# A change to a kernel

A Trainium2 kernel in raw Bass. Each change is traced through the code before it is run; then its result is given, and at the end why.

## The inputs

From the reference program:

~~~python
kernel_name = 'mk_gnn_resnorm_d4_gnn_r32_4c6b42'
~~~

The reference program's inputs, by name, type and shape:

~~~text
x: float32 [3125, 256]
src: int32 [50000]
dst: int32 [50000]
edge_type_3: int32 [50000]
edge_weight: float32 [50000]
L0_gnn_W: float32 [256, 256]
L0_gnn_b: float32 [256]
L0_gnn_mag_w: float32 [1, 256]
L0_gnn_mag_b: float32 [1]
L0_gnn_attn_w: float32 [1, 512]
L1_gnn_Win: float32 [256, 256]
L1_gnn_b_in: float32 [256]
L1_gnn_Wq: float32 [3, 256, 256]
L1_gnn_bq: float32 [3, 256]
L1_gnn_Wk: float32 [3, 256, 256]
L1_gnn_bk: float32 [3, 256]
L1_gnn_Wv: float32 [3, 256, 256]
L1_gnn_bv: float32 [3, 256]
L1_gnn_Eemb: float32 [3, 3, 256]
L1_gnn_Wo: float32 [3, 256, 256]
L1_gnn_bo: float32 [3, 256]
L1_gnn_ln_g: float32 [3, 256]
L1_gnn_ln_b: float32 [3, 256]
L1_gnn_W1: float32 [256, 256]
L1_gnn_b1: float32 [256]
L1_gnn_W2: float32 [256, 256]
L1_gnn_b2: float32 [256]
L2_gnn_W: float32 [256, 256]
L2_gnn_att_src: float32 [8, 32]
L2_gnn_att_dst: float32 [8, 32]
L2_gnn_bias: float32 [256]
L2_gnn_gamma: float32 [256]
L2_gnn_beta: float32 [256]
~~~

## The kernel

This version passes the check below. Parts that the changes do not touch are left out, as marked.

~~~python
from contextlib import ExitStack, contextmanager
import concourse.bass as bass
from concourse import mybir
ALU = mybir.AluOpType
ACT = mybir.ActivationFunctionType
AX = mybir.AxisListType
F32 = mybir.dt.float32
BF16 = mybir.dt.bfloat16
I32 = mybir.dt.int32
P = 128
N, D, E = 3125, 256, 50000
NT = -(-N // P)
NP = NT * P
LASTN = N - (NT - 1) * P
RT = 392
BT = 4
KEYPAD = NP - 1
LO = 64
NBS = 16
SB = NP // NBS
TS = 592
QB = 4
NQ = TS // QB
NBD = 32
DB = NP // NBD
TD = 496
GT = 16
RING, ROWS, LAG = 11, 8, 6
HROW, SPLITS = D + 12, 3
# ... lines 30 to 34 left out
CS = 64
HS, HL = CS // 2, 5
CB = 4
# ... lines 38 to 53 left out
    def link(ins):
        count[0] += 1
        ins.then_inc(sem, 1)
        eng.wait_ge(sem, count[0])
    return link
def constants(nc, K, dram):
    with phase(nc, "const", "iota memset chain load eye last") as (block, s):
        @block.gpsimd
        def _(pool):
# ... lines 63 to 74 left out
            pool.affine_select(out=K["ident"][:, :], in_=K["ident"][:, :], compare_op=ALU.not_equal, fill=1.0,
                               base=0, pattern=[[-1, P]], channel_multiplier=1).then_inc(s["eye"], 1)
            pool.affine_select(out=K["earlier"][:, :], in_=K["earlier"][:, :], compare_op=ALU.is_gt, fill=0.0,
                               base=0, pattern=[[-1, P]], channel_multiplier=1).then_inc(s["eye"], 1)
            pool.affine_select(out=K["later"][:, :], in_=K["later"][:, :], compare_op=ALU.is_gt, fill=0.0,
                               base=0, pattern=[[1, P]], channel_multiplier=-1).then_inc(s["eye"], 1)
        @block.sync
        def _(sp):
# ... lines 83 to 88 left out
            full = E // RT
# ... lines 90 to 99 left out
            dve.tensor_copy(K["row"][:, :], K["i_row"][:, :]).then_inc(s["chain"], 1)
# ... lines 101 to 105 left out
    def link(ins):
        count[0] += 1
        assert count[0] <= per
        ins.then_inc(sem, 1)
        eng.wait_ge(sem, i * per + count[0])
    return link
def sort_prepare(dve, K, B, s):
    W, T, SB, TG, full = B["W"], B["T"], B["SB"], B["TG"], [P, RT]
    i_t, blk, place, placei, rawrec, padrec, here, run = (B[n] for n in
                                                          ("i_t", "blk", "place", "placei", "rawrec", "padrec", "here", "run"))
    cnt, til, til_i, tcol, bt, bti, junk, ps_o, ps_n = (B[n] for n in
                                                        ("cnt", "til", "til_i", "tcol", "bt", "bti", "junk", "ps_o", "ps_n"))
    link = linker(dve, s["chain"])
# ... lines 119 to 147 left out
        link(dve.scalar_tensor_tensor(out=junk[:, g % 2, :], in0=til[:, 1, :], scalar=tcol[:, g:g + 1],
                                      in1=K["ones"][:, 0:1].broadcast_to([P, SB]), op0=ALU.is_le, op1=ALU.mult,
                                      accum_out=bt[:, g:g + 1]))
# ... lines 151 to 188 left out
def scatter(pool, rec, placei, rawrec, sc, top=None):
# ... lines 190 to 201 left out
    for q in range(2):
        pool.wait_ge(sc[q], 128 * ((RT // 8 + 1 - q) // 2))
def sort_tables(nc, K, tag, T, W, rec, oth, kl, trow, pairs, mtab=None, ohtab=None):
    TG, NQ, FULL = -(-T // P), T // QB, T // P
    with ExitStack() as ctx:
        def sb(name, shape, dt=F32):
            return ctx.enter_context(nc.sbuf_tensor(f"{tag}_{name}", shape, dt))
# ... lines 209 to 214 left out
        with phase(nc, tag + "c", "load kl turned cp kb st0 st1 done rowf") as (block, s):
            st = [s["st0"], s["st1"]]
            @block.sync
            def _(sp):
                sp.dma_start(recs[:, :, :].rearrange("p j c -> p (j c)"),
                             rec.rearrange("(p j) c -> p (j c)", p=P)).then_inc(s["load"], 16)
# ... lines 221 to 230 left out
                else:
                    for n in range(W + 1):
# ... lines 233 to 235 left out
                        sp.dma_start(ohtab[n:n + 1, FULL * P * P:T * P].rearrange("a (t e) -> (a t) e", e=P),
                                     ohr[0:T - FULL * P, n % 2, FULL, :]).then_inc(st[n % 2], 16)
# ... lines 238 to 240 left out
            def _(dve):
                if mtab is None:
                    four = trow[:, :].rearrange("p (a b) -> p a b", b=4)
                    dve.tensor_scalar(pairs[:, :], four[:, :, 3], 8, None, ALU.logical_shift_left).then_inc(s["rowf"], 1)
                    for u in (2, 1, 0):
                        dve.wait_ge(s["rowf"], 5 - 2 * u)
                        dve.tensor_tensor(pairs[:, :], pairs[:, :], four[:, :, u], ALU.bitwise_or).then_inc(s["rowf"], 1)
# ... lines 248 to 264 left out
                for g in range(TG):
                    w = min(P, T - g * P)
                    dve.wait_ge(s["turned"], g + 1)
# ... lines 268 to 271 left out
                if mtab is not None:
                    for g in range(TG):
                        w = min(P, T - g * P)
                        ins = dve.tensor_tensor(kb[0:w, 0, g, :], kT[0:w, g, :], kT[0:w, g, :], ALU.mult)
                    ins.then_inc(s["kb"], 1)
                else:
                    for n in range(W + 1):
                        if n >= 2:
                            dve.wait_ge(st[n % 2], 32 * (n // 2))
                        dve.tensor_scalar(ohr[:, n % 2, :, :], kT[:, :, :], float(n) if n < W else 0.0, None,
                                          ALU.is_equal if n < W else ALU.is_lt).then_inc(s["kb"], 1)
            @block.tensor
            def _(pe):
                pe.wait_ge(s["kl"], 1)
                for g in range(TG):
                    w = min(P, T - g * P)
                    pe.transpose(ps_k[g][0:w, :], kl[:, g * P:g * P + w], K["ident"][:, :]).then_inc(s["turned"], 1)
def type_counts(nc, K, cnttab):
    NH, W3, NB, full = NP // LO, TYPES * LO, RT // BT, [P, RT]
    with ExitStack() as ctx:
        def sb(name, shape, dt=F32):
            return ctx.enter_context(nc.sbuf_tensor(f"tc_{name}", shape, dt))
# ... lines 294 to 298 left out
        with phase(nc, "tc", "chain hot cnt hist st") as (block, s):
            @block.vector
            def _(dve):
# ... lines 302 to 308 left out
                with dve.Fori(0, NB // 2) as i:
                    for par in range(2):
                        j = i * (2 * BT) + par * BT
                        dve.wait_ge(s["cnt"], i * 2 + par + 1)
                        dve.tensor_tensor(oh_hi[:, par], K["row"][:, 0:NH].unsqueeze(1).broadcast_to([P, BT, NH]),
                                          hi[:, bass.ds(j, BT)].unsqueeze(2).broadcast_to([P, BT, NH]),
                                          ALU.is_equal).then_inc(s["hot"], 1)
                        dve.tensor_tensor(oh_lo[:, par], K["row"][:, 0:W3].unsqueeze(1).broadcast_to([P, BT, W3]),
                                          tlo[:, bass.ds(j, BT)].unsqueeze(2).broadcast_to([P, BT, W3]),
                                          ALU.is_equal).then_inc(s["hot"], 1)
# ... lines 319 to 321 left out
            def _(pe):
                pe.sem_inc(s["cnt"], 2)
                pe.matmul(ps_h[0:NH, 0:W3], K["zero"][:, 0:NH], K["zero"][:, 0:W3], start=True, stop=False,
                          skip_group_check=True)
                with pe.Fori(0, NB // 2) as i:
                    for par in range(2):
                        pe.wait_ge(s["hot"], i * 4 + par * 2 + 2)
# ... lines 329 to 338 left out
def rotation_place(dve, K, B, s):
    rec, none, place, act_f, a, b, c, half_pi, tot, nbi, nbf, placei, batches = (B[n] for n in "rec none place act_f a b c half_pi tot nbi nbf placei batches".split())
    link = linker(dve, s["chain"])
# ... lines 342 to 346 left out
    link(dve.scalar_tensor_tensor(out=b[:, :], in0=a[:, :], scalar=-PI2_A, in1=K["raw_w"][:, :],
                                  op0=ALU.mult, op1=ALU.add))
    link(dve.scalar_tensor_tensor(out=a[:, :], in0=a[:, :], scalar=-PI2_B, in1=b[:, :],
                                  op0=ALU.mult, op1=ALU.add))
# ... lines 351 to 357 left out
    link(dve.scalar_tensor_tensor(out=rec[:, :, 2], in0=b[:, :], scalar=-2.0, in1=b[:, :],
                                  op0=ALU.mult, op1=ALU.mult))
    link(dve.scalar_tensor_tensor(out=rec[:, :, 3], in0=b[:, :], scalar=2.0, in1=c[:, :],
                                  op0=ALU.mult, op1=ALU.mult))
    link(dve.tensor_tensor(a[:, :], rec[:, :, 0], rec[:, :, 1], ALU.min))
# ... lines 363 to 365 left out
    dve.tensor_copy(tot[:, 0:1], place[:, RT - 1:RT]).then_inc(s["pads"], 1)
    dve.wait_ge(s["mm"], 1)
    link(dve.tensor_scalar(place[:, :], place[:, :], B["ps_y"][:, 0:1], -1.0 - 2.0 * P * RT, ALU.add, ALU.add))
    link(dve.tensor_tensor(place[:, :], place[:, :], act_f[:, :], ALU.mult))
    link(dve.tensor_scalar(place[:, :], place[:, :], 2.0 * P * RT, None, ALU.add))
    dve.tensor_copy(placei[:, :], place[:, :]).then_inc(s["placed"], 1)
    link(dve.tensor_scalar(nbi[:, 0:1], B["ps_y"][0:1, 1:2], float(2 * CS * CB - 1), None, ALU.add))
    link(dve.tensor_scalar(nbi[:, 1:2], nbi[:, 0:1], (2 * CS * CB).bit_length() - 1, None, ALU.logical_shift_right))
    link(dve.tensor_copy(nbf[:, 0:1], nbi[:, 1:2]))
    link(dve.tensor_scalar(nbf[:, 1:2], nbf[:, 0:1], 1.0, None, ALU.max))
    link(dve.tensor_copy(batches[:, :], nbf[:, 1:2]))
    dve.sem_inc(s["nb"], 1)
def rotation_angles(act, K, B, s):
    a, b, c, half_pi = (B[n] for n in "a b c half_pi".split())
    act.wait_ge(s["sin"], 1)
    act.activation(b[:, :], a[:, :], ACT.Sin, scale=0.5).then_inc(s["sins"], 1)
    act.wait_ge(s["sin"], 2)
    act.activation(c[:, :], c[:, :], ACT.Sin, bias=half_pi[:, 0:1], scale=-0.5).then_inc(s["sins"], 1)
def rotation_count(pe, K, B, s):
    tot, ps_y = (B[n] for n in "tot ps_y".split())
    pe.wait_ge(s["pads"], 2)
    pe.matmul(ps_y[:, 0:1], K["later"][:, :], tot[:, 0:1], start=True, stop=True, skip_group_check=True)
    pe.matmul(ps_y[:, 1:2], K["ones"][:, :], tot[:, 0:1], start=True, stop=True,
              skip_group_check=True).then_inc(s["mm"], 1)
def rotation_blank(sp, K, B, s):
    none, c, steps = (B[n] for n in "none c steps".split())
    sp.wait_ge(s["pads"], 1)
    for half in range(2):
        sp.dma_start(steps[0:P * RT].rearrange("(p h j) c -> p h (j c)", p=P, h=2)[:, half, :],
                     none[:, :, :].rearrange("p j c -> p (j c)")).then_inc(s["padst"], 16)
# ... lines 396 to 416 stand in the diff
    link(dve.tensor_scalar(kc[:, 2:3], kc[:, 0:1], HL, 1, ALU.logical_shift_right, ALU.bitwise_and))
    link(dve.tensor_copy(rc[:, 0:1], kc[:, 2:3]))
# ... lines 419 to 441 stand in the diff
        I, J, C1, SN = (rec2[:, :, q] for q in range(4))
        link(dve.tensor_tensor(w[:, 0, :], J, I, ALU.subtract))
        link(dve.scalar_tensor_tensor(out=w[:, 1, :], in0=w[:, 0, :], scalar=rc[:, 0:1], in1=I,
                                      op0=ALU.mult, op1=ALU.add))
        link(dve.scalar_tensor_tensor(out=w[:, 2, :], in0=w[:, 0, :], scalar=rc[:, 0:1], in1=J,
                                      op0=ALU.mult, op1=ALU.subtract))
        link(dve.tensor_scalar(oth[:, :], w[:, 2, :], -1.0, float(D - 1), ALU.mult, ALU.min))
        link(dve.tensor_scalar(own[:, h, :], w[:, 1, :], float(D - 1), None, ALU.min))
        link(dve.tensor_scalar(w[:, 3, :], w[:, 0, :], 0.0, rc[:, 0:1], ALU.not_equal, ALU.max))
        link(dve.scalar_tensor_tensor(out=w[:, 4, :], in0=w[:, 1, :], scalar=float(D), in1=w[:, 3, :],
                                      op0=ALU.is_lt, op1=ALU.mult))
        link(dve.tensor_tensor(alpha[:, :], w[:, 4, :], C1, ALU.mult))
        link(dve.scalar_tensor_tensor(out=beta[:, :], in0=SN, scalar=rc[:, 1:2], in1=w[:, 4, :],
# ... lines 455 to 485 stand in the diff
    dve.sem_inc(s["free"], 1)
# ... lines 487 to 546 stand in the diff
        pe.wait_ge(s["ms"], k * CB + c + 1)
# ... lines 548 to 559 stand in the diff
    n = pe.value_load(batches[0:1, 0:1], min_val=1, max_val=NCB // 2)
    pe.wait_ge(s["init"], 1)
    both = M[:, :, :].rearrange("p q n -> p (q n)")
    pe.matmul(ps_m[:, :, :].rearrange("p q n -> p (q n)"), K["ident"][:, :], both, start=True, stop=True,
# ... lines 564 to 604 stand in the diff
                    mm = pe.matmul(ps_R[c // 2][:, c % 2, q, :], Bm[:, h, c, q * P:(q + 1) * P], TF[:, c, :],
                                   start=True, stop=True, skip_group_check=True)
# ... lines 607 to 635 stand in the diff
            ins.then_inc(s["rs"], 1)
    for c in range(CB):
        kept(n * 2, c)
def rotation_fetch(sp, K, B, s):
    rec2, batches, steps = (B[n] for n in "rec2 batches steps".split())
    def fetch(b):
        sp.wait_ge(s["free"], b + 1)
        for g in range(2):
            for r in range(2):
                at = g * CS + r * HS
                sp.dma_start(rec2[at:at + HS, :, :],
                             steps[bass.ds(b * (CS * CB), CS * CB), :].rearrange("(c g k) f -> g k c f", g=2, k=HS)[g]
                             ).then_inc(s["rec"], 16)
    sp.wait_ge(s["nb"], 1)
    n = sp.value_load(batches[0:1, 0:1], min_val=1, max_val=NCB // 2)
    sp.wait_ge(s["listed"], 1)
    fetch(0)
    with sp.Fori(0, n) as i:
        for h in range(2):
            fetch(i * 2 + h + 1)
def order_and_rotate(nc, K, by_target, by_source, steps, batches, M):
    with ExitStack() as ctx:
        def sb(name, shape, dt=F32):
# ... lines 659 to 677 stand in the diff
        sorts = []
        for i, given in enumerate((by_target, by_source)):
            W, T = given["W"], given["T"]
            SB, TG = NP // W, -(-T // P)
            q = given["tag"]
            sorts.append(dict(
                given, **temps, SB=SB, TG=TG, placei=sb(q + "placei", full, I32), rawrec=sb(q + "rawrec", [P, RT, 2], I32),
                padrec=sb(q + "padrec", [P, T, 2], I32), cnt=sb(q + "cnt", [P, SB]), til=sb(q + "til", [P, 4, SB]),
# ... lines 686 to 694 stand in the diff
        with phase(nc, "or", names, K["marks"]) as (block, s):
            sems = [{n: s[f"{q['tag']}_{n}"] for n in each.split()} for q in sorts]
            sc = K["marks"]
# ... lines 698 to 704 stand in the diff
                pool.wait_ge(s["placed"], 1)
                scatter(pool, steps, B["placei"], B["rec"], sc[0:2], P * RT - 1)
                pool.sem_inc(s["listed"], 1)
                for q, t, pair in zip(sorts, sems, (sc[2:4], sc[4:6])):
                    pool.wait_ge(t["padst"], 16)
                    pool.wait_ge(t["placed"], 1)
                    scatter(pool, q["rec"], q["placei"], q["rawrec"], pair)
            @block.sync
            def _(sp):
                rotation_blank(sp, K, B, s)
                for q, t in zip(sorts, sems):
                    sort_store(sp, q, t)
                rotation_fetch(sp, K, B, s)
                for t in sems:
                    sp.wait_ge(t["row"], 16)
            @block.vector
            def _(dve):
                rotation_place(dve, K, B, s)
                for q, t in zip(sorts, sems):
                    sort_prepare(dve, K, q, t)
# ... lines 725 to 736 left out
def segment_sums(nc, tag, K, H, W, htab, adtab, estab, blocks, quads, ohtab, oth, kl, accT, selftab):
    HC = max(1, H // 4)
    H4 = H // HC
    M = H4 * NBD
# ... lines 741 to 747 left out
    with ExitStack() as ctx:
        def sb(name, shape, dt=F32):
            return ctx.enter_context(nc.sbuf_tensor(f"{tag}_{name}", shape, dt))
        def pb(name, shape):
            return ctx.enter_context(nc.psum_tensor(f"{tag}_{name}", shape, F32))
# ... lines 753 to 761 left out
        own, far = sb("own", [P, H]), sb("far", [P, 2])
        adp = sb("adp", [P, SPLITS, HC, TD], BF16) if S2 > 1 else None
        with ExitStack() as cp:
# ... lines 765 to 770 left out
            with phase(nc, tag + "p", "bt load bto adb esb mm cp btx consts") as (block, s):
# ... lines 772 to 781 left out
                def _(dve):
# ... lines 783 to 786 left out
                    dve.tensor_reduce(sel[:, :], K["ident"][:, :].rearrange("p (h n) -> p n h", n=NBD), AX.X,
                                      ALU.add).then_inc(s["btx"], 1)
                    link(dve.tensor_reduce(quad4[:, :], K["ident"][:, :].rearrange("p (h n) -> p h n", n=NBD), AX.X, ALU.add))
                    dve.wait_ge(s["btx"], 4)
                    dve.tensor_copy(quad[:, :].rearrange("p (h n) -> p h n", n=NBD),
                                    quad4[:, :].unsqueeze(2).broadcast_to([P, 4, NBD])).then_inc(s["btx"], 1)
                    link(dve.tensor_reduce(own[96:128, :], K["ident"][96:128, ROW0:ROW0 + SPLITS * H]
                                           .rearrange("p (s h) -> p h s", h=H), AX.X, ALU.add))
                    link(dve.tensor_scalar(far[:, 0:1], K["ident"][:, PAD:PAD + 1], -FAR, None, ALU.mult))
                    link(dve.tensor_scalar(far[:, 1:2], K["ident"][:, PAD:PAD + 1], FAR, None, ALU.mult))
# ... lines 797 to 807 left out
                    dve.tensor_scalar(bto[:, :], btx[0:DB, 1:1 + TD], K["col"][0:DB, :], None, ALU.is_equal).then_inc(s["bto"], 1)
# ... lines 809 to 829 left out
                def _(act):
                    for c in range(HC if estab is not None else 0):
                        act.wait_ge(s["mm"], HC + c + 1)
                        act.activation(est[0:M, c, :], ps_p[HC + c][0:M, 0:TD], ACT.Copy).then_inc(s["esb"], 1)
        cm = ctx.enter_context(ExitStack())
        sm = lambda name, shape, dt=F32: cm.enter_context(nc.sbuf_tensor(f"{tag}_{name}", shape, dt))
        pm = lambda name, shape: cm.enter_context(nc.psum_tensor(f"{tag}_{name}", shape, F32))
# ... lines 837 to 839 left out
        R = sm("R", [P, 2, GT, C], BF16)
# ... lines 841 to 845 left out
        B = sm("B", [P, 2, SPLITS, S2, HC, GT], BF16)
# ... lines 847 to 856 left out
        ps_y = pm("psy", [P, 3, NBD])
        with ExitStack() as rs:
            rings = [rs.enter_context(nc.semaphore(f"{tag}_ring{r}")) for r in range(RING)]
            names = ("zero clear turn row ctl peak group A adst drop keep spread sel R scale D dc lx dx exd hot E agg take grow "
                     + " ".join(f"oh{r}" for r in range(ROWS)))
            with phase(nc, tag + "m", names, rings) as (block, s):
# ... lines 863 to 891 left out
                def _(act):
                    act.wait_ge(s["zero"], 1)
                    for g in range(2 if S2 > 1 else 0):
                        act.activation(B[0:M, g, :, 0], adp[0:M, :, :, g * GT:(g + 1) * GT],
                                       ACT.Copy).then_inc(s["adst"], 1)
                    for st in range(STEPS):
# ... lines 898 to 903 left out
                        if st % PER == 1 and st >= PER + 1 and st // PER - 1 < NG:
# ... lines 905 to 908 left out
                            for lo, hi in ((0, 64), (64, 96)):
                                ins = act.activation(R[lo:hi, g % 2].rearrange("p t (q h) -> p h q t", h=H4),
# ... lines 911 to 935 left out
                def _(pe):
# ... lines 937 to 942 left out
                    for st in range(STEPS):
                        c, b = st - LAG, st - 1
                        if st < NBT:
# ... lines 946 to 948 left out
                            for u in range(4):
                                tr = pe.matmul(ps_t[ROW0:ROW0 + SPLITS * H, u, :], hg[:, st % RING, u, D:W].bitcast(BF16)[:, 0:SPLITS * H],
# ... lines 951 to 970 left out
                        if st % PER == 1 and st >= PER + 1 and st // PER - 1 < NG:
# ... lines 972 to 977 left out
                            for h in range(H4):
                                for n in range(SPLITS):
                                    mm = pe.matmul(ps_x[n * NBD:(n + 1) * NBD, h].rearrange("p s c t -> p (s c t)"),
                                                   K["identb"][0:M, h * NBD:(h + 1) * NBD],
                                                   B[0:M, g % 2, n].rearrange("p s c t -> p (s c t)"), start=True, stop=True,
                                                   skip_group_check=True)
                            mm.then_inc(s["sel"], 1)
                        if 0 <= c - 2 < NBT:
# ... lines 986 to 989 left out
                            for u in range(4):
# ... lines 991 to 996 left out
                                mm = pe.matmul(ps_g[e % 2][0:H, u, 2, :], exd[:, e % 3, u, :],
                                               hot[:, e // PER % 2, (e % PER) * 4 + u, :], start=True, stop=True,
                                               skip_group_check=True)
                            mm.then_inc(s["agg"], 1)
                            if (e + 1) % PER == 0 and (e + 1) // PER < NG:
# ... lines 1002 to 1005 left out
                                if H > 1:
                                    pe.matmul(ps_y[:, 0:2, :].rearrange("p v n -> p (v n)"), quad[:, :],
                                              spread[:, g % 2].rearrange("p c n -> p (c n)"), start=True, stop=True,
                                              skip_group_check=True)
# ... lines 1010 to 1017 left out
                def _(dve):
# ... lines 1019 to 1035 left out
                    for st in range(STEPS):
# ... lines 1037 to 1043 left out
                        if 0 <= f < NBT:
                            four = dve.value_load(quads[0:1, f:f + 1], min_val=0, max_val=2 ** 31 - 1)
                            at = [((four >> (8 * u) if u else four) & 255).with_bounds(min_val=0, max_val=DB - 1) for u in range(4)]
# ... lines 1047 to 1078 left out
                                dve.tensor_tensor(hot[:, g % 2], K["row"][:, 0:NBD].unsqueeze(1).broadcast_to([P, GT, NBD]),
                                                  kl[:, g * GT:(g + 1) * GT].unsqueeze(2).broadcast_to([P, GT, NBD]),
                                                  ALU.is_equal).then_inc(s["hot"], 1)
# ... lines 1082 to 1134 left out
        if selftab is not None:
            TQ, NQ4 = 124, TD // 124
            with ExitStack() as cf:
# ... lines 1138 to 1143 left out
                ps_f = [cf.enter_context(nc.psum_tensor(f"{tag}_psf{i}", [P, HC, P], F32)) for i in range(4)]
                ps_k = cf.enter_context(nc.psum_tensor(f"{tag}_psk", [P, 512], F32))
                with phase(nc, tag + "f", "load turn pT chain mm sw ex st") as (block, s):
# ... lines 1147 to 1159 left out
                    def _(pe):
                        for q in range(NQ4):
                            for k in range(HC):
                                tr = pe.transpose(ps_f[q][0:TQ, k, :], peaks[:, k, q * TQ:(q + 1) * TQ], K["ident"][:, :])
# ... lines 1164 to 1182 left out
                            ins = dve.tensor_scalar(lastT[:, q, :], K["row"][0:TQ, 0:DB], bc[:, 0, q:q + 1], bc[:, 2, q:q + 1],
                                                    ALU.is_equal, ALU.mult)
# ... lines 1185 to 1196 left out
def sums_to_nodes(nc, tag, K, H, accT, acc, htab, Hd, selftab, selfs):
    with ExitStack() as ctx:
        ps = [ctx.enter_context(nc.psum_tensor(f"{tag}_psb{i}", [P, 512], F32)) for i in range(4)]
# ... lines 1200 to 1222 left out
def project(nc, tag, K, src, w, dst, C=D, bias=None, entry=ACT.Copy):
    with ExitStack() as ctx:
        xT = ctx.enter_context(nc.sbuf_tensor(f"{tag}_xT", [P, 3, 2, P], F32))
        ps_x = [ctx.enter_context(nc.psum_tensor(f"{tag}_psx{i}", [P, 2, P], F32)) for i in range(2)]
        ps_o = [ctx.enter_context(nc.psum_tensor(f"{tag}_pso{i}", [P, 512], F32)) for i in range(4)]
# ... lines 1228 to 1230 left out
                def turn(t):
                    if t >= 2:
                        pe.wait_ge(s["xT"], t - 1)
                    for k in range(2):
                        tr = pe.transpose(ps_x[t % 2][:, k, :], src[:, t, k * P:(k + 1) * P], K["ident"][:, :])
                    tr.then_inc(s["turn"], 1)
# ... lines 1237 to 1279 left out
                link(dve.tensor_scalar(co[:, 0:1], K["ident"][:, 0:1], -FAR, None, ALU.mult))
                link(dve.tensor_scalar(co[:, 1:2], K["ident"][:, 1:2], 2.0 * FAR, None, ALU.mult))
                link(dve.tensor_scalar(co[:, 2:3], K["ident"][:, 2:3], -FAR, None, ALU.mult))
# ... lines 1283 to 1290 left out
        def sb(name, shape, dt=F32):
            return ctx.enter_context(nc.sbuf_tensor(f"at_{name}", shape, dt))
        def pb(name, shape):
            return ctx.enter_context(nc.psum_tensor(f"at_{name}", shape, F32))
# ... lines 1295 to 1335 left out
                def turn(t):
                    if t >= 2:
                        pe.wait_ge(s["xT"], t - 1)
                    for k in range(2):
                        tr = pe.transpose(ps_x[t % 2][:, k, :], Hd[:, t, k * P:(k + 1) * P], K["ident"][:, :])
                    tr.then_inc(s["turn"], 1)
# ... lines 1342 to 1383 left out
def edge_attention(nc, K, kvtab, qtab, mtab, oth, kl, pairs, kv, acc):
    G, R = HEADS1, 4
    HN = G * NBS
    with ExitStack() as ctx:
        def sb(name, shape, dt=F32):
            return ctx.enter_context(nc.sbuf_tensor(f"ea_{name}", shape, dt))
        def pb(name, shape):
            return ctx.enter_context(nc.psum_tensor(f"ea_{name}", shape, F32))
# ... lines 1392 to 1442 left out
                def turn(b, i, r, later):
                    pe.wait_ge(kv_s[r], i * (16 * QB) + 16 * QB)
                    if later:
                        pe.wait_ge(s["kT"], b)
                    for u in range(QB):
                        for k in range(2):
                            tr = pe.transpose(ps_t[:, u, k, :], kv[:, r, u, k * P:(k + 1) * P], K["ident"][:, :])
                    tr.then_inc(s["turn"], 1)
# ... lines 1451 to 1567 left out
                dve.tensor_tensor(hot[:, :, :], K["row"][:, 0:NBS].unsqueeze(1).broadcast_to([P, TS, NBS]),
                                  kl[:, :].unsqueeze(2).broadcast_to([P, TS, NBS]), ALU.is_equal).then_inc(s["hot"], 1)
# ... lines 1570 to 1582 left out
        def sb(name, shape, dt=F32):
            return ctx.enter_context(nc.sbuf_tensor(f"au_{name}", shape, dt))
        def pb(name, shape):
            return ctx.enter_context(nc.psum_tensor(f"au_{name}", shape, F32))
# ... lines 1587 to 1592 left out
        ps_m = [pb(f"psm{i}", [P, D]) for i in range(4)]
        ps_y = pb("psy", [P, D])
# ... lines 1595 to 1721 left out
    st, X = K["st"], K["X"][:, :, :]
# ... lines 1723 to 1765 left out
def dense(nc, tag, K, src, w, b, dst, entry=ACT.Copy):
# ... lines 1767 to 1769 left out
def type_rows(nc, K):
    with nc.psum_tensor("ps_ty", [P, 512], F32) as ps, phase(nc, "ty", "mm cp") as (block, s):
# ... lines 1772 to 1781 left out
    st, X = K["st"], K["X"][:, :, :]
# ... lines 1783 to 1821 left out
    st, X = K["st"], K["X"][:, :, :]
# ... lines 1823 to 1861 left out
        def sb(name, shape, dt=F32):
            return ctx.enter_context(nc.sbuf_tensor(name, shape, dt))
        def scratch(name, shape, dt=F32):
            return nc.dram_tensor(name, shape, dt, kind="Internal").ap()
        K = dict(
            marks=[ctx.enter_context(nc.semaphore(f"mark{i}")) for i in range(6)],
            rings=[ctx.enter_context(nc.semaphore(f"ring{i}")) for i in range(4)], mrow=sb("mrow", [P, NBS * NBS], BF16),
            X=sb("X", [P, NT, D]), st=sb("st", [P, 4, NT]),
            ident=sb("ident", [P, P]), identb=sb("identb", [P, P], BF16), earlier=sb("earlier", [P, P]), ones=sb("ones", [P, P]), zero=sb("zero", [P, D + LO], BF16), later=sb("later", [P, P]),
            col=sb("col", [P, 1]), row=sb("row", [P, 2 * P]),
        )
        rows = lambda w: w.rearrange("(k p) n -> p k n", p=P)
# ... lines 1874 to 2000 left out
~~~

## The check

Each version is built for the chip and then run in the instruction-level simulator with its race detector on. The run must end, and the outputs must be finite and agree with the reference within bounds. A version can fail by a data race, a semaphore race, a deadlock, NaN or inf, wrong values, a read of memory that it has not written, or a refusal by the build. The simulator fills memory that was never written with NaN and refuses most reads of bytes that still belong to an earlier tile.

## Change 1, to the kernel above

~~~diff
--- before.py
+++ after.py
@@ -396,21 +396,19 @@
     sp.dma_start(steps[P * RT:P * RT + CS * CB].rearrange("(p j) c -> p (j c)", p=P),
                  none[:, 0:CS * CB // P, :].rearrange("p j c -> p (j c)")).then_inc(s["padst"], 16)
 def rotation_masks(dve, K, B, s):
-    LV = (CS - 1).bit_length()
     ki, kc, kf, kcf, mask, maskT, rc, Y, M = (B[n] for n in "ki kc kf kcf mask maskT rc Y M".split())
     link = linker(dve, s["chain2"])
     dve.wait_ge(s["iota"], 2)
     link(dve.tensor_scalar(kc[:, 1:2], kc[:, 0:1], HS - 1, None, ALU.bitwise_and))
-    link(dve.tensor_scalar(kc[:, 2:3], kc[:, 0:1], 1, HS, ALU.logical_shift_right, ALU.bitwise_and))
-    link(dve.tensor_tensor(kc[:, 1:2], kc[:, 1:2], kc[:, 2:3], ALU.bitwise_or))
-    for v in range(LV):
-        link(dve.tensor_scalar(ki[:, 1, :], ki[:, 0, :], CS - 1, v, ALU.bitwise_and, ALU.logical_shift_right))
+    for v in range(HL):
+        link(dve.tensor_scalar(ki[:, 1, :], ki[:, 0, :], HS - 1, v, ALU.bitwise_and, ALU.logical_shift_right))
         link(dve.tensor_copy(kf[:, :], ki[:, 1, :]))
         link(dve.tensor_scalar(kc[:, 2:3], kc[:, 1:2], v, None, ALU.logical_shift_right))
         link(dve.tensor_scalar(kc[:, 3:4], kc[:, 2:3], 1, None, ALU.bitwise_and))
         link(dve.tensor_copy(kcf[:, 0:2], kc[:, 2:4]))
-        link(dve.tensor_scalar(kcf[:, 2:3], kcf[:, 0:1], -1.0, None, ALU.add))
-        link(dve.tensor_scalar(mask[:, v, :], kf[:, :], kcf[:, 2:3], kcf[:, 1:2], ALU.is_equal, ALU.mult))
+        if v == 0:
+            link(dve.tensor_scalar(kcf[:, 2:3], kcf[:, 0:1], -1.0, None, ALU.add))
+            link(dve.tensor_scalar(mask[:, :], kf[:, :], kcf[:, 2:3], kcf[:, 1:2], ALU.is_equal, ALU.mult))
         link(dve.tensor_scalar(kcf[:, 2:3], kcf[:, 0:1], 1.0, None, ALU.add))
         link(dve.tensor_scalar(kcf[:, 3:4], kcf[:, 1:2], -1.0, 1.0, ALU.mult, ALU.add))
         link(dve.tensor_scalar(maskT[:, v, :], kf[:, :], kcf[:, 2:3], kcf[:, 3:4], ALU.is_equal, ALU.mult))
@@ -419,23 +417,21 @@
     for g in range(2):
         at = slice(g * CS, (g + 1) * CS)
         link(dve.tensor_copy(B["eye"][at, :], K["ident"][at, at]))
-    link(dve.memset(B["V"][:, :, :, :].rearrange("p c k n -> p (c k n)"), 0.0))
     link(dve.memset(B["TF"][:, :, :].rearrange("p c n -> p (c n)"), 0.0))
     link(dve.tensor_scalar(rc[:, 1:2], rc[:, 0:1], 2.0, -1.0, ALU.mult, ALU.add))
     for q in range(2):
         link(dve.tensor_scalar(Y[:, :], K["row"][:, :], float(-q * P), None, ALU.add))
         link(dve.tensor_scalar(M[:, q, :], Y[:, :], K["col"][:, 0:1], None, ALU.is_equal))
     link(dve.memset(B["R"][:, :, :, :].rearrange("p c q n -> p (c q n)"), 0.0))
-    link(dve.memset(B["S"][:, :, :].rearrange("p c n -> p (c n)"), 0.0))
+    link(dve.memset(B["S"][:, 1].rearrange("p c n -> p (c n)"), 0.0))
     dve.sem_inc(s["S"], 1)
     dve.sem_inc(s["init"], 1)
 def rotation_vector(dve, K, B, s):
-    LV = (CS - 1).bit_length()
-    NCH = 9 + 2 * (2 * CB + 1) + 7
+    NCH = 9 + 9 + 2 + 3 + 9
     mask, maskT, rc, rec2, w, own, oth, alpha, beta, la, lb = (B[n] for n in
                                                                "mask maskT rc rec2 w own oth alpha beta la lb".split())
-    Lm, Am, Bm, Bx, S, T, TF, Y, ps_r, ps_a, ps_w, ps_y, batches = (B[n] for n in
-                                                                    "Lm Am Bm Bx S T TF Y ps_r ps_a ps_w ps_y batches".split())
+    Am, Bm, Bx, S, T, TF, Y, ps_r, ps_a, ps_w, ps_y, batches = (B[n] for n in
+                                                                "Am Bm Bx S T TF Y ps_r ps_a ps_w ps_y batches".split())
     early, late = slice(0, CS), slice(CS, 2 * CS)
     def parameters(link, b, h):
         dve.wait_ge(s["rec"], b * 64 + 64)
@@ -455,31 +451,41 @@
                                       op0=ALU.mult, op1=ALU.mult))
         dve.sem_inc(s["free"], 1)
         dve.sem_inc(s["par"], 1)
-    def rights(link, h):
-        for c in range(CB):
+    def rights(link, h, cs, last):
+        for c in cs:
             link(dve.tensor_scalar(Bm[:, h, c, :], K["row"][:, :], own[:, h, c:c + 1], alpha[:, c:c + 1],
                                    ALU.is_equal, ALU.mult))
             link(dve.tensor_scalar(Bx[:, c, :], K["row"][:, :], oth[:, c:c + 1], beta[:, c:c + 1],
                                    ALU.is_equal, ALU.mult))
-        link(dve.tensor_tensor(Bm[:, h], Bm[:, h], Bx[:, :, :], ALU.add))
-    def lefts(link, b, h):
-        dve.wait_ge(s["row"], b + 1)
-        for c in range(CB):
-            link(dve.tensor_scalar(la[:, c, :], ps_r[:, c, :], own[:, h, c:c + 1], alpha[:, c:c + 1],
+        if last:
+            link(dve.tensor_tensor(Bm[:, h], Bm[:, h], Bx[:, :, :], ALU.add))
+    def lefts(link, h, cs):
+        for c in cs:
+            link(dve.tensor_scalar(la[:, h, c, :], ps_r[:, c, :], own[:, h, c:c + 1], alpha[:, c:c + 1],
                                    ALU.is_equal, ALU.mult))
             link(dve.tensor_scalar(lb[:, c, :], ps_r[:, c, :], oth[:, c:c + 1], beta[:, c:c + 1],
                                    ALU.is_equal, ALU.mult))
-        link(dve.tensor_tensor(la[:, :, :], la[:, :, :], lb[:, :, :], ALU.add))
+    def joined(link, h):
+        link(dve.tensor_tensor(la[:, h], la[:, h], lb[:, :, :], ALU.add))
         dve.sem_inc(s["l"], 1)
-    def levels(link, h):
-        for c in range(CB):
-            ins = dve.tensor_tensor(Lm[:, h, c], la[:, c, :].unsqueeze(1).broadcast_to([P, LV, P]), mask[:, :, :], ALU.mult)
+        for at in (early, late):
+            ins = dve.tensor_tensor(T[at, h, :, 0, :], la[at, h, :, at],
+                                    mask[at, :].unsqueeze(1).broadcast_to([CS, CB, CS]), ALU.mult)
         link(ins)
     def turned(link, b, h):
         dve.wait_ge(s["turn"], b + 1)
-        for c in range(CB):
-            ins = dve.tensor_tensor(Am[:, h, c], ps_a[:, c, :].unsqueeze(1).broadcast_to([P, LV, P]), maskT[:, :, :], ALU.mult)
+        link(dve.tensor_tensor(T[:, h, :, 1, :], ps_a[:, :, :],
+                               maskT[:, 0, :].unsqueeze(1).broadcast_to([P, CB, CS]), ALU.mult))
+        link(dve.tensor_tensor(T[:, h].rearrange("p c k n -> p (c k) n"), T[:, h].rearrange("p c k n -> p (c k) n"),
+                               B["eye"][:, :].unsqueeze(1).broadcast_to([P, 2 * CB, CS]), ALU.add))
+        for v in range(1, HL):
+            ins = dve.tensor_tensor(Am[:, v - 1], ps_a[:, :, :],
+                                    maskT[:, v, :].unsqueeze(1).broadcast_to([P, CB, CS]), ALU.mult)
         link(ins)
+        dve.sem_inc(s["ti"], 1)
+    def added(b, h, v):
+        dve.wait_ge(s["w"], b * HL + v)
+        dve.tensor_tensor(T[:, h], ps_w[:, :, :, :], T[:, h], ALU.add).then_inc(s["tt"], 1)
     def copied(k, c):
         dve.wait_ge(s["y"], k * CB + c + 1)
         dve.tensor_copy(Y[:, :], ps_y[:, :]).then_inc(s["ys"], 1)
@@ -487,60 +493,78 @@
     n = dve.value_load(batches[0:1, 0:1], min_val=1, max_val=NCB // 2)
     link = linker(dve, s["chain4"])
     parameters(link, 0, 0)
-    rights(link, 0)
-    lefts(link, 0, 0)
-    levels(link, 0)
+    dve.wait_ge(s["row"], 1)
+    lefts(link, 0, range(CB))
+    joined(link, 0)
     turned(link, 0, 0)
+    rights(link, 0, range(CB), True)
+    added(0, 0, 1)
     with dve.Fori(0, n) as i:
         for h in range(2):
             b = i * 2 + h
+            g = 1 - h
             link = loop_linker(dve, s["chain3"], b, NCH)
+            parameters(link, b + 1, g)
+            copied(b, 0)
+            dve.tensor_tensor(S[:, h], K["row"][:, :].unsqueeze(1).broadcast_to([P, CB, D]),
+                              own[:, h, :].unsqueeze(2).broadcast_to([P, CB, D]), ALU.is_equal).then_inc(s["S"], 1)
+            dve.wait_ge(s["tt"], b * 3 + 1)
+            added(b, h, 2)
             dve.wait_ge(s["r"], b + 1)
-            for kind, left in ((0, Lm), (1, Am)):
-                for at in (early, late):
-                    ins = dve.tensor_tensor(T[at, :, kind, :], left[at, h, :, 0, at],
-                                            B["eye"][at, :].unsqueeze(1).broadcast_to([CS, CB, CS]), ALU.add)
-                    if kind == 0 or at == early:
-                        link(ins)
-            ins.then_inc(s["tt"], 1)
-            for v in range(1, HL):
-                copied(b, v - 1)
-                if v == 1:
-                    parameters(link, b + 1, 1 - h)
-                if v == 2:
-                    rights(link, 1 - h)
-                if v == 3:
-                    lefts(link, b + 1, 1 - h)
-                if v == 4:
-                    levels(link, 1 - h)
-                dve.wait_ge(s["w"], b * HL + v)
-                dve.wait_ge(s["tt"], b * HL + v)
-                dve.tensor_tensor(T[:, :, :, :], ps_w[:, :, :, :], T[:, :, :, :], ALU.add).then_inc(s["tt"], 1)
-            dve.wait_ge(s["tt"], b * HL + HL)
-            link(dve.tensor_copy(TF[early, :, early], T[early, :, 1, :]))
-            link(dve.tensor_copy(TF[late, :, late], T[late, :, 1, :]))
-            dve.sem_inc(s["tz"], 1)
-            turned(link, b + 1, 1 - h)
-            dve.wait_ge(s["m"], b * CB + CB)
-            dve.tensor_tensor(S[:, :, :], K["row"][:, :].unsqueeze(1).broadcast_to([P, CB, D]),
-                              own[:, h, :].unsqueeze(2).broadcast_to([P, CB, D]), ALU.is_equal).then_inc(s["S"], 1)
+            dve.wait_ge(s["row"], b + 2)
+            lefts(link, g, (0, 1))
+            copied(b, 1)
+            lefts(link, g, (2, 3))
+            dve.wait_ge(s["tt"], b * 3 + 2)
+            added(b, h, 3)
+            joined(link, g)
+            copied(b, 2)
+            rights(link, g, (0, 1), False)
+            dve.wait_ge(s["tt"], b * 3 + 3)
+            dve.wait_ge(s["w"], b * HL + 4)
+            dve.tensor_tensor(TF[late, :, late], ps_w[late, :, 1, :], T[late, h, :, 1, :], ALU.add).then_inc(s["tl"], 1)
+            dve.tensor_tensor(T[early, h, :, 0, :], ps_w[early, :, 0, :], T[early, h, :, 0, :], ALU.add).then_inc(s["te"], 1)
+            dve.tensor_tensor(TF[early, :, early], ps_w[early, :, 1, :], T[early, h, :, 1, :], ALU.add).then_inc(s["tz"], 1)
+            turned(link, b + 1, g)
+            copied(b, 3)
+            rights(link, g, (2, 3), False)
+            added(b + 1, g, 1)
+            rights(link, g, (), True)
     for c in range(CB):
         copied(n * 2, c)
 def rotation_tensor(pe, K, B, s):
-    own, la, Lm, Am, Bm, S, T, TF, V, VX, R, Y = (B[n] for n in "own la Lm Am Bm S T TF V VX R Y".split())
+    own, la, Am, Bm, S, T, TF, X, VX, R, Y = (B[n] for n in "own la Am Bm S T TF X VX R Y".split())
     ps_m, ps_r, ps_a, ps_v, ps_w, ps_R, ps_y, M, batches = (B[n] for n in
                                                             "ps_m ps_r ps_a ps_v ps_w ps_R ps_y M batches".split())
+    early, late = slice(0, CS), slice(CS, 2 * CS)
     def rows(b, h):
         pe.wait_ge(s["par"], b + 1)
         for c in range(CB):
             mm = pe.matmul(ps_r[:, c, :], own[:, h, c:c + 1].broadcast_to([P, P]), K["ident"][:, :],
                            start=True, stop=True, skip_group_check=True)
         mm.then_inc(s["row"], 1)
-    def turn(b):
+    def turn(b, h):
         pe.wait_ge(s["l"], b + 1)
         for c in range(CB):
-            tr = pe.transpose(ps_a[:, c, :], la[:, c, :], K["ident"][:, :])
-        tr.then_inc(s["turn"], 1)
+            for at in (early, late):
+                mm = pe.matmul(ps_a[at, c, :], la[at, h, c, at], K["ident"][at, at], start=True, stop=True,
+                               skip_group_check=True)
+        mm.then_inc(s["turn"], 1)
+    def level(h, v):
+        for c in range(CB):
+            for at in (early, late):
+                mm = pe.matmul(ps_v[at, c, :], Am[at, v - 1, c, :], T[at, h, c, 0, :], start=True, stop=True,
+                               skip_group_check=True)
+        mm.then_inc(s["v"], 1)
+    def closed(h):
+        for c in range(CB):
+            for at in (early, late):
+                pe.matmul(ps_w[at, c, 0, :], T[at, h, c, 1, :], X[at, c, :], start=True, stop=True, skip_group_check=True)
+        for c in range(CB):
+            for at in (early, late):
+                mm = pe.matmul(ps_w[at, c, 1, :], X[at, c, :], T[at, h, c, 1, :], start=True, stop=True,
+                               skip_group_check=True)
+        mm.then_inc(s["w"], 1)
     def ahead(k, c):
         if c == 0:
             pe.wait_ge(s["rs"], k + 1)
@@ -548,12 +572,12 @@
         for q in range(2):
             mm = pe.matmul(ps_y[:, :], R[:, c, q, :], M[:, q, :], start=(q == 0), stop=(q == 1))
         mm.then_inc(s["y"], 1)
-    def applied(k, c):
+    def applied(k, g, c):
         if c == 0:
             pe.wait_ge(s["S"], k + 1)
         pe.wait_ge(s["ys"], k * CB + c + 1)
         for q in range(2):
-            mm = pe.matmul(ps_m[:, q, :], S[:, c, q * P:(q + 1) * P], Y[:, :], start=False, stop=True,
+            mm = pe.matmul(ps_m[:, q, :], S[:, g, c, q * P:(q + 1) * P], Y[:, :], start=False, stop=True,
                            skip_group_check=True)
         mm.then_inc(s["m"], 1)
     pe.wait_ge(s["nb"], 1)
@@ -564,41 +588,43 @@
               skip_group_check=True)
     pe.sem_inc(s["r"], 1)
     rows(0, 0)
-    turn(0)
+    turn(0, 0)
+    pe.wait_ge(s["ti"], 1)
+    level(0, 1)
+    pe.wait_ge(s["vs"], 1)
+    closed(0)
     with pe.Fori(0, n) as i:
         for h in range(2):
             b = i * 2 + h
-            for v in range(1, HL):
-                pe.wait_ge(s["tt"], b * HL + v)
-                for c in range(CB):
-                    for kind, left in ((0, Am), (1, Lm)):
-                        mm = pe.matmul(ps_v[:, c, kind, :], left[:, h, c, v, :], T[:, c, kind, :], start=True, stop=True,
-                                       skip_group_check=True)
-                mm.then_inc(s["v"], 1)
-                ahead(b, v - 1)
+            g = 1 - h
+            for v in range(2, HL):
+                pe.wait_ge(s["tt"], b * 3 + v - 1)
+                level(h, v)
                 if v == 2:
-                    rows(b + 1, 1 - h)
-                if v == 4:
-                    turn(b + 1)
+                    rows(b + 1, g)
+                ahead(b, v - 2)
                 pe.wait_ge(s["vs"], b * HL + v)
-                for c in range(CB):
-                    for kind in range(2):
-                        mm = pe.matmul(ps_w[:, c, kind, :], V[:, c, 1 - kind, :], T[:, c, kind, :], start=True, stop=True,
-                                       skip_group_check=True)
-                mm.then_inc(s["w"], 1)
-                applied(b, v - 1)
-            pe.wait_ge(s["tt"], b * HL + HL)
+                closed(h)
+                applied(b, g, v - 2)
+            turn(b + 1, g)
+            pe.wait_ge(s["tl"], b + 1)
             for c in range(CB):
-                mm = pe.matmul(ps_v[:, c, 1, :], Lm[:, h, c, HL, :], T[:, c, 1, :], start=True, stop=True,
-                               skip_group_check=True)
+                mm = pe.matmul(ps_R[0][early, c // 2, c % 2, 0:CS], la[late, h, c, early], TF[late, c, late],
+                               start=True, stop=True, skip_group_check=True)
             mm.then_inc(s["v"], 1)
+            ahead(b, CB - 1)
+            pe.wait_ge(s["ti"], b + 2)
+            level(g, 1)
+            pe.wait_ge(s["te"], b + 1)
             pe.wait_ge(s["vs"], b * HL + HL)
             for c in range(CB):
-                mm = pe.matmul(ps_w[0:CS, c, 1, :], T[:, c, 0, :], VX[:, c, :], start=True, stop=True,
-                               skip_group_check=True)
+                mm = pe.matmul(ps_R[1][early, c // 2, c % 2, 0:CS], T[early, h, c, 0, :], VX[early, c, :],
+                               start=True, stop=True, skip_group_check=True)
             mm.then_inc(s["w"], 1)
-            pe.wait_ge(s["rs"], b + 1)
             pe.wait_ge(s["tz"], b + 1)
+            pe.wait_ge(s["vs"], b * HL + HL + 1)
+            closed(g)
+            applied(b, g, CB - 1)
             pe.wait_ge(s["tx"], b + 1)
             for c in range(CB):
                 for q in range(2):
@@ -607,29 +633,34 @@
             mm.then_inc(s["r"], 1)
     for c in range(CB):
         ahead(n * 2, c)
-        applied(n * 2, c)
+        applied(n * 2, 1, c)
 def rotation_scalar(act, K, B, s):
-    V, VX, TF, R, ps_m, ps_v, ps_w, ps_R, M, batches = (B[n] for n in "V VX TF R ps_m ps_v ps_w ps_R M batches".split())
+    X, VX, TF, R, ps_m, ps_v, ps_R, M, batches = (B[n] for n in "X VX TF R ps_m ps_v ps_R M batches".split())
     early, late = slice(0, CS), slice(CS, 2 * CS)
+    def product(b, v):
+        act.wait_ge(s["v"], b * HL + v)
+        act.activation(X[:, :, :], ps_v[:, :, :], ACT.Copy).then_inc(s["vs"], 1)
     def kept(k, c):
         act.wait_ge(s["m"], k * CB + c + 1)
         act.activation(M[:, :, :], ps_m[:, :, :], ACT.Copy).then_inc(s["ms"], 1)
     act.wait_ge(s["nb"], 1)
     n = act.value_load(batches[0:1, 0:1], min_val=1, max_val=NCB // 2)
     act.sem_inc(s["rs"], 1)
+    product(0, 1)
     with act.Fori(0, n) as i:
         for h in range(2):
             b = i * 2 + h
-            for v in range(1, HL):
-                act.wait_ge(s["v"], b * HL + v)
-                for at in (early, late):
-                    ins = act.activation(V[at, :, :, at], ps_v[at, :, :, :], ACT.Copy)
-                ins.then_inc(s["vs"], 1)
-                kept(b, v - 1)
+            for v in range(2, HL):
+                product(b, v)
+                kept(b, v - 2)
             act.wait_ge(s["v"], b * HL + HL)
-            act.activation(VX[:, :, :], ps_v[:, :, 1, :], ACT.Copy).then_inc(s["vs"], 1)
+            act.activation(VX[early, :, :], ps_R[0][early, :, :, 0:CS].rearrange("p a b n -> p (a b) n"),
+                           ACT.Copy).then_inc(s["vs"], 1)
+            product(b + 1, 1)
             act.wait_ge(s["w"], b * HL + HL)
-            act.activation(TF[early, :, late], ps_w[early, :, 1, :], ACT.Copy).then_inc(s["tx"], 1)
+            act.activation(TF[early, :, late], ps_R[1][early, :, :, 0:CS].rearrange("p a b n -> p (a b) n"),
+                           ACT.Copy).then_inc(s["tx"], 1)
+            kept(b, CB - 1)
             act.wait_ge(s["r"], b + 2)
             for q in range(2):
                 ins = act.activation(R[:, 2 * q:2 * q + 2], ps_R[q][:, :, :, :], ACT.Copy)
@@ -659,19 +690,19 @@
             return ctx.enter_context(nc.sbuf_tensor(f"or_{name}", shape, dt))
         def pb(name, shape):
             return ctx.enter_context(nc.psum_tensor(f"or_{name}", shape, F32))
-        full, LV = [P, RT], (CS - 1).bit_length()
+        full = [P, RT]
         B = dict(
             rec=sb("rec", [P, RT, 4]), none=sb("none", [P, RT // 2, 4]), place=sb("rplace", full), placei=sb("rplacei", full, I32),
             act_f=sb("act_f", full), a=sb("a", full), b=sb("b", full), c=sb("c", full), half_pi=sb("half_pi", [P, 1]),
             tot=sb("tot", [P, 2]), nbi=sb("nbi", [1, 2], I32), nbf=sb("nbf", [1, 2]), batches=batches, steps=steps, M=M,
-            ki=sb("ki", [P, 2, P], I32), kc=sb("kc", [P, 4], I32), kf=sb("kf", [P, P]), kcf=sb("kcf", [P, 4]),
-            mask=sb("mask", [P, LV, P]), maskT=sb("maskT", [P, LV, P]), rc=sb("rc", [P, 2]), rec2=sb("rec2", [P, CB, 4]),
+            ki=sb("ki", [P, 2, CS], I32), kc=sb("kc", [P, 4], I32), kf=sb("kf", [P, CS]), kcf=sb("kcf", [P, 4]),
+            mask=sb("mask", [P, CS]), maskT=sb("maskT", [P, HL, CS]), rc=sb("rc", [P, 2]), rec2=sb("rec2", [P, CB, 4]),
             w=sb("w", [P, 6, CB]), own=sb("own", [P, 2, CB]), oth=sb("oth", [P, CB]), alpha=sb("alpha", [P, CB]),
-            beta=sb("beta", [P, CB]), la=sb("la", [P, CB, P]), lb=sb("lb", [P, CB, P]), Lm=sb("Lm", [P, 2, CB, LV, P]),
-            Am=sb("Am", [P, 2, CB, LV, P]), Bm=sb("Bm", [P, 2, CB, D]), Bx=sb("Bx", [P, CB, D]), S=sb("S", [P, CB, D]),
-            T=sb("T", [P, CB, 2, CS]), TF=sb("TF", [P, CB, P]), V=sb("V", [P, CB, 2, P]), VX=sb("VX", [P, CB, CS]), eye=sb("eye", [P, CS]), R=sb("R", [P, CB, 2, P]), Y=sb("Y", [P, D]),
-            ps_m=pb("psm", [P, 2, D]), ps_r=pb("psr", [P, CB, P]), ps_a=pb("psa", [P, CB, P]),
-            ps_v=pb("psv", [P, CB, 2, CS]), ps_w=pb("psw", [P, CB, 2, CS]), ps_R=[pb(f"psR{i}", [P, 2, 2, P]) for i in range(2)],
+            beta=sb("beta", [P, CB]), la=sb("la", [P, 2, CB, P]), lb=sb("lb", [P, CB, P]),
+            Am=sb("Am", [P, HL - 1, CB, CS]), Bm=sb("Bm", [P, 2, CB, D]), Bx=sb("Bx", [P, CB, D]), S=sb("S", [P, 2, CB, D]),
+            T=sb("T", [P, 2, CB, 2, CS]), TF=sb("TF", [P, CB, P]), X=sb("X", [P, CB, CS]), VX=sb("VX", [P, CB, CS]), eye=sb("eye", [P, CS]), R=sb("R", [P, CB, 2, P]), Y=sb("Y", [P, D]),
+            ps_m=pb("psm", [P, 2, D]), ps_r=pb("psr", [P, CB, P]), ps_a=pb("psa", [P, CB, CS]),
+            ps_v=pb("psv", [P, CB, CS]), ps_w=pb("psw", [P, CB, 2, CS]), ps_R=[pb(f"psR{i}", [P, 2, 2, P]) for i in range(2)],
             ps_y=pb("psy", [P, D]))
         temps = dict(i_t=sb("i_t", full, I32), blk=sb("blk", full), place=sb("place", full), here=sb("here", [P, 3, RT]),
                      run=sb("run", [P, 3, RT]))
@@ -686,9 +717,10 @@
                 til_i=sb(q + "til_i", [P, 2, SB], I32), tcol=sb(q + "tcol", [P, TG]), bt=sb(q + "bt", [P, TG]),
                 bti=sb(q + "bti", [P, TG], I32), junk=sb(q + "junk", [P, 2, SB]),
                 ps_o=B["ps_R"][i][:, :, :, :].rearrange("p a b c -> p (a b c)"),
-                ps_n=B[("ps_v", "ps_w")[i]][:, :, :, :].rearrange("p a b c -> p (a b c)")))
+                ps_n=(B["ps_w"][:, :, :, :].rearrange("p a b c -> p (a b c)") if i else
+                      B["ps_v"][:, :, :].rearrange("p a c -> p (a c)"))))
         names = "chain chain2 chain3 chain4 S sin sins mm pads padst placed nb init listed iota"
-        names += " rec free par row l turn v vs w tt tx tz r rs y ys m ms"
+        names += " rec free par row l turn v vs w tt ti tl te tx tz r rs y ys m ms"
         each = "chain cnt offs pads padst here run put tiles tilest placed row"
         for given in (by_target, by_source):
             names += "".join(f" {given['tag']}_{n}" for n in each.split())
@@ -698,7 +730,7 @@
             @block.gpsimd
             def _(pool):
                 ki, kc = B["ki"], B["kc"]
-                pool.iota(ki[:, 0, :], pattern=[[HS, 2], [0, 2], [1, HS]], base=0, channel_multiplier=0).then_inc(s["iota"], 1)
+                pool.iota(ki[:, 0, :], pattern=[[0, 2], [1, HS]], base=0, channel_multiplier=0).then_inc(s["iota"], 1)
                 pool.iota(kc[:, 0:1], pattern=[[0, 1]], base=0, channel_multiplier=1).then_inc(s["iota"], 1)
                 pool.sem_inc(s["ms"], 1)
                 pool.wait_ge(s["padst"], 48)
~~~

### Trace

1. The diff, hunk by hunk.
- `rotation_masks`: five levels instead of six; `mask` becomes [P, 64], `maskT` [P, 5, 64]; `ki` iota and `kf` shrink to 64 columns; `V` memset goes; only `S[:, 1]` is zeroed.
- `rotation_vector`: `NCH` is rewritten; `rights`, `lefts`, `joined`, `turned`, `added` are split up; the loop is reordered; new semaphores `ti`, `tl`, `te`.
- `rotation_tensor`: half-array matmuls into `ps_a`, `ps_v`, `ps_w`, `ps_R`; new `level`, `closed`; `S` gets two slots.
- `rotation_scalar`: `X` replaces `V`; `VX` and the `TF` corner come from `ps_R`.
- Allocations: `ps_a`, `ps_v` halve to 1 KiB; `T`, `la`, `S` double; `Lm` goes.

2. Masks. Is everything in `mask` and `maskT` written before use? `mask` is written at `v == 0`, and `maskT[:, v, :]` at v = 0..4, each through `link`. `kcf[:, 2:3]` is rewritten before the `maskT` comparison at every v. The iota pattern `[[0, 2], [1, HS]]` gives 64 values, matching `ki` [P, 2, 64]. Nothing is left unwritten here.

3. Are X, VX, TF and S written before they are read? `X` is filled whole by `product`. `VX` is filled and read on `early` only. `TF` is zeroed whole. `applied(0, 1, c)` reads `S[:, 1]`, which is zeroed, and `S[:, 0]` is written in trip b = 0 before `applied(1, 0, c)`, whose wait is `s["S"] >= 2`; the init increment plus that write gives exactly 2.

4. Counts of `v`, `vs`, `w`. The preamble gives `v` = 1, `vs` = 1, `w` = 1. Trip b adds levels 2, 3, 4, then the `ps_R` product, then the next level 1: five each. In trip 0 the waits 2, 3, 4, 5, 6 match the increments; in trip 1 they are 7 to 11. The waits `b * HL + v` agree.

5. Count of `tt`. `added(0, 0, 1)` gives 1; each trip adds `added(b, h, 2)`, `added(b, h, 3)`, `added(b + 1, g, 1)`, so three. The waits `b * 3 + 1`, `+ 2`, `+ 3` are met in order.

6. Overwrites. Could `TF[late, :, late]` be written while the previous trip's final matmuls read it? `dve.wait_ge(s["r"], b + 1)` stands earlier in the same trip, and `r` reaches b + 1 only after trip b - 1's matmuls (one increment is initial). Could the new `ps_R[0]` product overwrite data that ScalarE is still copying to `R`? `ahead(b, 0)` waits `rs >= b + 1`, before that product on the same queue. `closed(g)` overwrites `ps_w` only after `tz`, the last VectorE read of it; the sums on `te` and `tl` precede it on that queue, and the Trainium skill gives VectorE as strict FIFO.

7. Slot reuse in `T` and `la`. Trip b's `joined` writes `T[at, g, :, 0, :]` and `la[:, g]`, last read by TensorE in trip b - 1 up to the `w` increment (b - 1) * 5 + 5. VectorE has waited in `added(b, h, 2)` for `w >= b * 5 + 2`, which is later. The `la` write in `lefts` also follows that wait. These orders hold.

8. Bank sharing. Half-size `ps_a` and `ps_v` might land in one 2 KiB bank; the padding rule of `psum_tensor` is not printed. TensorE writes `ps_v` for the first level only after `ti`, so after VectorE has read `ps_a`, and `turn(b + 1, g)` follows `vs >= b * 5 + 4`. No overlap between an access to one and an access to the other appears.

9. The chain. The printed link body asserts `count[0] <= per`, increments the semaphore by 1 and waits `i * per + count[0]`. Each trip must therefore make exactly `per` links. Before the change `NCH` is 9 + 18 + 7 = 34. Links then: `parameters` 9 (w0, w1, w2, oth, own, w3, w4, alpha, beta), `rights` 9, `lefts` 9, `levels` 1, `turned` 1, the `T` fills 3, the `TF` copies 2. That sums to 34 and agrees.

10. Now `NCH = 9 + 9 + 2 + 3 + 9` = 32. Links per trip after the change:
- `parameters(link, b + 1, g)`: 9, unchanged; running total 9.
- `lefts(link, g, (0, 1))`: two per c, 4; total 13.
- `lefts(link, g, (2, 3))`: 4; total 17.
- `joined(link, g)`: the add is 1; the two mask products share one `link(ins)` after the `for at` loop, 1; total 19.
- `rights(link, g, (0, 1), False)`: 4; total 23.
- `turned`: product, eye add, and one `link(ins)` after the v loop, 3; total 26.
- `rights(link, g, (2, 3), False)`: 4; total 30.
- `rights(link, g, (), True)`: 1; total 31.

11. Does any other instruction of the loop make up the missing one? `copied` increments `ys`, `added` increments `tt`, the `S` comparison `S`, and the three `T`/`TF` sums `tl`, `te`, `tz`. None uses `link` or `chain3`; the preamble uses `chain4`. The formula counts nine for `lefts` plus its add and then two more for `joined`, which has only one further link. The head of `loop_linker` is left out, but its printed body has no padding increment.

12. By hand: trip b = 0 waits 1..31 and leaves `chain3` at 31. Trip b = 1 first links in `parameters`: the increment brings `chain3` to 32, and the wait asks for 1 * 32 + 1 = 33. The only later increments of `chain3` are on VectorE, behind that wait. The assertion `31 <= 32` does not refuse it. Since `h` runs over 0 and 1 and `min_val=1`, trip b = 1 always runs.

13. What the others do then: TensorE issues `rows(2, 0)` only at `par >= 3`, which never comes, and ScalarE starves too. VectorE stands still.

14. Weighing: the orders in trip 0 hold on the printed lines, and the link shortfall is certain on every schedule at the second half-trip. The forecast is a hang, VectorE waiting for `chain3` to reach 33 while it stands at 32.

Verdict before the run: it deadlocks (chance of passing: 4 in 100).

### Result

The version deadlocked.

~~~text
DeadlockException: Deadlock detected!
simulate(): machine quiescent with 23 timeline(s) still parked — deadlock:
  Core 0: DVE waits for an instruction of its own.
  The program has branches, so an instruction said to be still to come may never run.
  Core 0: DVE is stuck at I-7196 (TensorScalarPtr, kernel.py:440): or_chain3 (Sem120) is 32 and must be >= 33. DVE I-6994 (TensorTensor, kernel.py:439) adds 1 on each pass of its loop, and DVE is stuck in that loop at I-7196; 61 more instructions would add to it.
  Core 0: PL is stuck at I-8070 (EventSemaphore): barrier_Pool_Activation_PE_DVE_SP_gather (Sem96) is 0 and must be >= 4. DVE I-8065 (Drain, just before kernel.py:244) would add 1, but comes 102 instructions after I-7196, where DVE is stuck; 131 more instructions would add to it.
  Core 0: ACT is st
~~~

## Trying a fix

Step 12 found this fault, on the counts of steps 10 and 11: `or_chain3` at 32 against 33 is DVE in the second half-trip. The message's line 440 is its second instruction there. `NCH` has to state the 31 links made, so the `lefts` term becomes 8.

~~~diff
--- before.py
+++ after.py
@@ -428,5 +428,5 @@
     dve.sem_inc(s["init"], 1)
 def rotation_vector(dve, K, B, s):
-    NCH = 9 + 9 + 2 + 3 + 9
+    NCH = 9 + 8 + 2 + 3 + 9
     mask, maskT, rc, rec2, w, own, oth, alpha, beta, la, lb = (B[n] for n in
                                                                "mask maskT rc rec2 w own oth alpha beta la lb".split())
~~~

With `NCH` at 31, half-trip b starts with `chain3` at 31 * b and its first link waits for 31 * b + 1, so the chain keeps pace and the assertion holds at 31. No allocation or order changes. The remaining risk is a race or wrong value beyond the second half-trip that the hang hid, chiefly in reused `T`, `la` and `ps_R`; the recounted `v`, `vs`, `w` and `tt` agree, so a pass is likely. Chance of passing: 88 in 100.

The patched version passed the check.

The run confirms that 31 is the right count and that the hang hid no other fault which the check sees. It does not settle timings other than the simulated ones, and the patched version was not run on a chip. The patch cures the fault: only the constant changes, no order is added, and no overlap or part of the change is given up.

## Why change 1 failed

The rule that decides the case is in the printed link body: with `ins.then_inc(sem, 1)` and then `eng.wait_ge(sem, i * per + count[0])`, each half-trip must make exactly `per` links. The assertion catches only too many.

The add that the old `lefts` linked now belongs to `joined`, yet the second 9 still counts it. Before the change 34 links met an `NCH` of 34. A chip would hang too: the Trainium skill's hang guide lists unsatisfiable semaphore waits as a cause.

The trace in hindsight. The trace's forecast was right, and by the real cause; steps 9 to 12 decided it. Recounted: 34 links before the change, 31 after; five increments each of `v`, `vs` and `w` per half-trip; three of `tt`.

Step 11 rested on the left-out head of `loop_linker`; the reported values and the pass with 31 show no padding increment there. Step 7's slot reuse over later half-trips ran only in the patched version, where the race detector found nothing. Step 8 rested on the unprinted bank placement of `ps_a` and `ps_v`; the pass does not show where they lie, only that the check met no fault there. The trace named no second fault, and none showed.

To carry over. When a change moves or splits the instructions in a loop whose waits use a hand-written per-trip count, recount the increments of one trip and compare them with the constant. An assertion of `<=` catches only more increments than the constant allows, and a shortfall shows at the second trip.
